# A change to a kernel

A Trainium2 kernel in raw Bass. Each change is traced through the code before it is run; then its result is given, and at the end why.

## The inputs

From the reference program:

~~~python
kernel_name = 'mk_conv_preact_d2_conv_nchw512_r2_f55387'
~~~

The reference program's inputs, by name, type and shape:

~~~text
x: float32 [16, 256, 32, 32]
L0_conv_conv_w: float32 [64, 256, 1, 1]
L0_conv_conv_b: float32 [64]
L0_conv_conv_k_w: float32 [1, 2, 1, 1]
L0_conv_conv_k_b: float32 [1]
L0_conv_conv_k2_w: float32 [1, 2, 1, 1]
L0_conv_conv_k2_b: float32 [1]
L0_conv_conv_kernel_w: float32 [25, 1, 1, 1]
L0_conv_conv_kernel_b: float32 [25]
L0_conv_conv_kernel2_w: float32 [9, 1, 1, 1]
L0_conv_conv_kernel2_b: float32 [9]
L0_conv_adap_bias: float32 [64]
L0_conv_atrous_bias: float32 [64]
L0_conv_fuse_w: float32 [256, 128, 1, 1]
L0_conv_fuse_b: float32 [256]
L1_conv_Wq: float32 [256, 256]
L1_conv_Wkv: float32 [512, 256]
L1_conv_Wout_w: float32 [256, 256]
L1_conv_Wout_b: float32 [256]
L1_conv_rel_h: float32 [31, 16]
L1_conv_rel_w: float32 [31, 16]
~~~

## The kernel

This version passes the check below. Parts that the changes do not touch are left out, as marked.

~~~python
from contextlib import ExitStack
import numpy as np
import concourse.bass as bass
from concourse import mybir
F32 = mybir.dt.float32
F32R = mybir.dt.float32r
BF16 = mybir.dt.bfloat16
ALU = mybir.AluOpType
ACT = mybir.ActivationFunctionType
AX = mybir.AxisListType
N, C, H, W = 16, 256, 32, 32
HW = H * W
HALF = HW // 2
NC2 = C // 128
CM = 64
GROUP = 8
EPS = 1e-5
BATCH = 4
ITERS = N // BATCH
PITCH = W + 2
PAIR = (H + 2) * PITCH
PADDED = (H + 4) * PITCH + 2
SPAN = H * PITCH
N1, N2 = 25, 9
SHARED = [5 * a + b for a in (0, 2, 4) for b in (0, 2, 4)]
ALONE = [t for t in range(N1) if t not in SHARED]
TAPS = ALONE + SHARED
NA = len(ALONE)
OFFSET = [(t // 5) * PITCH + t % 5 for t in TAPS]
PASSES = NA + 2 * N2
CHUNKS = [(q, min(4, PASSES - q)) for q in range(0, PASSES, 4)]
NCH = len(CHUNKS)
UCH = NA // 4
COLUMNS = 128 + CM + 2 * C + 2 + 2 * NC2
START = 1
CHMAX = max(n for _, n in CHUNKS)
WIN = 16
KEYS = WIN * WIN
IN0, IN1 = 8, 24
def tap_of(q):
    return q if q < NA + N2 else q - N2
def build(nc, x, cw_t, taps, columns, wkv, wout_t, out):
    with ExitStack() as ctx:
        def sb(name, shape, dt=F32):
            return ctx.enter_context(nc.sbuf_tensor(name, shape, dt))
        def pb(name):
            return ctx.enter_context(nc.psum_tensor(name, [128, HW], F32))
        def sem(name):
            return ctx.enter_context(nc.semaphore(name))
        xs = sb("xs", [128, N * NC2 * HW])
        fpad = sb("fpad", [128, 7 * PAIR + 4 * PITCH + 4 + SPAN])
        hl = [sb(f"hl{b}", [128, PADDED + 2], F32R) for b in range(2)]
        wdiag = [sb(f"wdiag{b}", [128, CHMAX * 128], F32R) for b in range(2)]
        uv = sb("uv", [128, 2 * HW])
        yd = [sb(f"yd{b}", [128, HW]) for b in range(2)]
        tmp = [sb(f"tmp{b}", [128, HALF]) for b in range(2)]
        cst = sb("cst", [128, COLUMNS])
        gmat, eye = cst[:, 0:128], cst[:, 128:192]
        fw, fwu = cst[:, 192:448], cst[:, 448:704]
# ... lines 60 to 69 left out
        gd = sb("gd", [128, ITERS * (N1 + N2)])
        gdi = sb("gdi", [128, N1 + N2])
        accg = sb("accg", [128, N * NC2 * 2])
        acc1 = sb("acc1", [128, N * NC2])
        acc_w = sb("acc_w", [128, N * NC2 * 4])
        mvs = sb("mvs", [128, N * NC2])
        at = sb("at", [128, NC2 * C])
# ... lines 77 to 79 left out
        junk = [fpad[:, free_p + 512 * b:free_p + 512 * (b + 1)].bitcast(BF16) for b in range(2)]
        l1 = fpad[:, 2 * PITCH + 2:2 * PITCH + 162]
# ... lines 82 to 109 left out
        pu, pv, pf, pd = pb("pu"), pb("pv"), pb("pf"), pb("pd")
# ... lines 111 to 113 left out
        s_dve = sem("dve_step")
# ... lines 115 to 130 left out
        s_gd = sem("d_values_ready")
        s_fb = sem("fusion_bias_ready")
        s_hi = sem("hi_parts_ready")
        s_hl = sem("hi_lo_ready")
        s_diag = sem("diagonals_ready")
        s_pass = sem("chunk_passed")
        s_uev, s_vev = sem("u_stored"), sem("v_stored")
        s_yd = sem("d_sums_ready")
        s_fuse = sem("fuse_half_done")
        s_tmp = sem("fused_half_in_tmp")
        s_add = sem("x1_half_ready")
        s_stat = sem("x1_statistic_done")
        s_xs = sem("x_sums_ready")
        s_tap0 = sem("first_taps_done")
        s_gdi = sem("pair_values_ready")
# ... lines 146 to 149 left out
        s_l1g = sem("x1_group_stats_done")
        s_l1e = sem("attention_part_stored")
# ... lines 152 to 156 left out
        def xh(n, c, h):
            return xs[:, bass.ds((n * NC2 + c) * HW + h * HALF, HALF)]
        def shifted(tile, base, off, parts=slice(0, 128), rows=slice(0, H)):
            full = tile[parts, bass.ds(base + off + rows.start * PITCH, (rows.stop - rows.start) * PITCH)]
            return full.rearrange("p (r c) -> p r c", c=PITCH)[:, :, 0:W]
        def image(ap):
            return ap.rearrange("p (r c) -> p r c", c=W)
        INTERIOR = 2 * PITCH + 2
        LO, HI = slice(0, 64), slice(64, 128)
# ... lines 166 to 169 left out
        def _(sp):
# ... lines 171 to 177 left out
            def store_rows(n, r0, r1):
                src = xs[:, bass.ds(n * NC2 * HW, NC2 * HW)].rearrange("p (c f) -> p c f", c=NC2)
                sp.dma_start(out_v[:, bass.ds(n * NC2, NC2), r0 * W:r1 * W],
                             src[:, :, r0 * W:r1 * W]).then_inc(s_store, 16)
            def outer_rows(i, s, j):
                sp.wait_ge(s_add, START + i * 16 + 4 * (s + 1))
                store_rows(i * BATCH + j, 0, IN0)
                store_rows(i * BATCH + j, IN1, H)
            def batch(i, last):
                outer_rows(i, 2, 0)
                outer_rows(i, 3, 1)
                if not last:
                    outer_rows(i + 1, 0, 2)
                    outer_rows(i + 1, 1, 3)
                for j in range(BATCH):
                    sp.wait_ge(s_inner, START + i * BATCH + (j + 1))
                    store_rows(i * BATCH + j, IN0, IN1)
            outer_rows(0, 0, 2)
            outer_rows(0, 1, 3)
            with sp.Fori(0, ITERS - 1) as i:
                batch(i, False)
            batch(ITERS - 1, True)
            sp.wait_ge(s_store, 16 * 3 * N)
        @block.gpsimd
        def _(pool):
# ... lines 203 to 239 left out
            def diagonals(i, m, k, fresh=False):
                j = m * NCH + k
                q0, n = CHUNKS[k]
                if not fresh:
                    pool.wait_ge(s_pass, START + i * (2 * NCH) + (j - 1))
                vals = gw[:, bass.ds((i * 2 + m) * (2 * PASSES) + 2 * q0, 2 * n)]
                pool.tensor_tensor(wdiag[j % 2][:, 0:n * 128].rearrange("p (q m) -> p q m", m=CM),
                                   eye.unsqueeze(1).to_broadcast([128, 2 * n, CM]),
                                   vals.unsqueeze(2).to_broadcast([128, 2 * n, CM]), ALU.mult).then_inc(s_diag, 1)
            def adds(i, s, j):
                for u in range(4):
                    pool.wait_ge(s_tmp, START + i * 16 + (4 * s + u + 1))
                    dst = xh(i * BATCH + j, u // 2, u % 2)
                    pool.tensor_tensor(dst, tmp[u % 2][:, :], dst, ALU.add).then_inc(s_add, 1)
            def channel_sums(i):
                pool.wait_ge(s_stat, (i + 1) * (10 * BATCH))
                sums = accg[:, bass.ds(i * 16, 16)].rearrange("p (n e) -> p n e", e=2)[:, :, 0]
                half = acc1[:, bass.ds(i * 8, 8)]
                pool.tensor_tensor(sums, sums, half, ALU.add).then_inc(s_l1, 1)
                pool.wait_ge(s_l1, i * 7 + 1)
                pool.tensor_tensor(sums, sums, mvs[:, bass.ds(i * 8, 8)], ALU.add).then_inc(s_sums, 1)
            def window_means(i):
# ... lines 262 to 276 left out
                pool.tensor_tensor(gnw.rearrange("p c j w -> p j c w"), cen,
                                   l1r.unsqueeze(3).to_broadcast([128, BATCH, NC2, 4]), ALU.mult).then_inc(s_gnw, 1)
            def batch(i, last):
                if not last:
                    for k in range(2):
                        diagonals(i + 1, 0, k)
                adds(i, 2, 0)
                adds(i, 3, 1)
                if not last:
                    for k in range(2, NCH):
                        diagonals(i + 1, 0, k)
                    for k in range(2):
                        diagonals(i + 1, 1, k)
                    adds(i + 1, 0, 2)
                    for k in range(2, 4):
                        diagonals(i + 1, 1, k)
                channel_sums(i)
                if not last:
                    for k in range(4, 6):
                        diagonals(i + 1, 1, k)
                window_means(i)
                if not last:
                    for k in range(6, NCH):
                        diagonals(i + 1, 1, k)
                    adds(i + 1, 1, 3)
# ... lines 302 to 305 left out
            adds(0, 0, 2)
            for k in range(2, NCH):
                diagonals(0, 1, k)
            adds(0, 1, 3)
            with pool.Fori(0, ITERS - 1) as i:
                batch(i, False)
            batch(ITERS - 1, True)
        @block.scalar
        def _(act):
# ... lines 315 to 342 left out
            def hi_a(i, first=False):
                if not first:
                    act.wait_ge(s_pass, START + i * (2 * NCH) - NCH)
                act.activation(hl[0][LO, 0:PADDED], fpad[LO, bass.ds((i + ITERS) * PAIR, PADDED)],
                               ACT.Copy).then_inc(s_hi, 1)
            def hi_b(i, first=False):
                if not first:
                    act.wait_ge(s_pass, START + i * (2 * NCH))
                for parts in (HI, LO):
                    act.activation(hl[1][parts, 0:PADDED], fpad[HI, bass.ds((i + ITERS) * PAIR, PADDED)],
                                   ACT.Copy).then_inc(s_hi, 1)
            def store_u(i, m):
                act.wait_ge(s_pass, START + i * (2 * NCH) + (m * NCH + UCH))
                act.activation(uv[:, 0:HW], pu[:, :], ACT.Copy).then_inc(s_uev, 1)
            def store_v(i, m):
                act.wait_ge(s_pass, START + i * (2 * NCH) + (m * NCH + NCH))
                act.activation(uv[:, HW:2 * HW], pv[:, :], ACT.Copy).then_inc(s_vev, 1)
            def fused(i, s, j, beside=None):
                for u in range(4):
                    v = 4 * s + u
                    act.wait_ge(s_fuse, START + i * 16 + (v + 1))
                    act.wait_ge(s_add, START + i * 16 + max(v - 1, 0))
                    n = i * BATCH + j
                    col = accg[:, bass.ds(n * 4 + u, 1)] if u % 2 == 0 else acc1[:, bass.ds(n * 2 + u // 2, 1)]
                    act.activation(tmp[u % 2][:, :], pf[:, (u % 2) * HALF:(u % 2 + 1) * HALF], ACT.Identity,
                                   bias=fb[:, u // 2:u // 2 + 1], accum_out=col).then_inc(s_tmp, 1)
                    if beside:
                        beside(u)
            def statistic(i, j, piece, number):
                wait, last_two = number
                if not last_two:
                    act.wait_ge(s_stat, wait)
                n = i * BATCH + j
                if piece < NC2:
                    act.activation(junk[piece % 2][:, 0:HW], xs[:, bass.ds((n * NC2 + piece) * HW, HW)], ACT.Square,
                                   bias=nwb[:, piece:piece + 1],
                                   accum_out=accg[:, bass.ds(n * 4 + (2 * piece + 1), 1)]).then_inc(s_stat, 1)
                else:
                    c, w = (piece - 2) // 4, (piece - 2) % 4
                    r, q = 4 + 8 * (w // 2), 4 + 8 * (w % 2)
                    img = image(xs[:, bass.ds((n * NC2 + c) * HW, HW)])
                    act.activation(junk[piece % 2][:, 0:KEYS].rearrange("p (r c) -> p r c", c=WIN),
                                   img[:, r:r + WIN, q:q + WIN], ACT.Copy, scale=1.0 / KEYS,
                                   accum_out=acc_w[:, bass.ds(n * 8 + (4 * c + w), 1)]).then_inc(s_stat, 1)
            def stats(i, s, j, pieces, done):
                act.wait_ge(s_add, START + i * 16 + 4 * (s + 1))
                for p in range(*pieces):
                    first = isinstance(done, int) and done + p - pieces[0] < 2
                    statistic(i, j, p, (done + (p - pieces[0] - 1), first))
            def image_p(i, m, s, j):
                store_u(i, m)
                store_v(i, m)
                fused(i, s, j)
            def first_tap1(i):
                act.wait_ge(s_yd, START + i * 4)
                act.activation(gdi[:, :], gd[:, bass.ds(i * (N1 + N2), N1 + N2)], ACT.Copy).then_inc(s_gdi, 1)
                act.wait_ge(s_gdi, i + 1)
                act.activation(image(pd[:, :]), shifted(fpad, i * PAIR, OFFSET[0]), ACT.Copy,
                               scale=gdi[:, 0:1]).then_inc(s_tap0, 1)
            def first_tap2(i):
                act.activation(image(yd[1][:, :]), shifted(fpad, i * PAIR, OFFSET[NA]), ACT.Copy,
                               scale=gdi[:, N1:N1 + 1]).then_inc(s_tap0, 1)
            def group_stats(i):
                act.wait_ge(s_l1g, i + 1)
                act.activation(l1[:, 0:16], pf[:, HALF:HALF + 16], ACT.Copy, scale=1.0 / HW).then_inc(s_l1e, 1)
            def inner_vectors(i):
                act.wait_ge(s_vec, i + 1)
                act.wait_ge(s_inner, START + i * BATCH)
                act.activation(l1[:, 104:136], pu[:, 0:32], ACT.Copy).then_inc(s_l1e, 1)
            def batch(i, last):
                done = i * 40 + 10
                if not last:
                    hi_a(i + 1)
                    first_tap1(i + 1)
                fused(i, 2, 0, lambda u: stats(i, 1, 3, (2 + u, 3 + u), done + u))
                fused(i, 3, 1, lambda u: stats(i, 1, 3, (6 + u, 7 + u), done + 4 + u))
                stats(i, 1, 3, (0, 2), done + 8)
                if not last:
                    first_tap2(i + 1)
                stats(i, 2, 0, (0, 10), done + 10)
                if not last:
                    hi_b(i + 1)
                    store_u(i + 1, 0)
                    store_v(i + 1, 0)
                    fused(i + 1, 0, 2, lambda u: stats(i, 3, 1, (2 + 2 * u, 4 + 2 * u), done + 20 + 2 * u))
                else:
                    stats(i, 3, 1, (2, 10), done + 20)
                stats(i, 3, 1, (0, 2), done + 28)
                if not last:
                    stats(i + 1, 0, 2, (0, 10), done + 30)
                    store_u(i + 1, 1)
                group_stats(i)
                if not last:
                    store_v(i + 1, 1)
                inner_vectors(i)
                if not last:
                    fused(i + 1, 1, 3)
# ... lines 440 to 447 left out
            act.wait_ge(s_atm, 1)
            act.activation(at[:, :], pd[:, 0:NC2 * C], ACT.Copy).then_inc(s_at, 1)
            store_f(ITERS - 1)
            act.wait_ge(s_gd, 1)
            first_tap1(0)
            act.wait_ge(s_gw, 6)
            first_tap2(0)
            act.wait_ge(s_hl, 2)
            act.wait_ge(s_fb, 1)
            image_p(0, 0, 0, 2)
            stats(0, 0, 2, (0, 10), 0)
            image_p(0, 1, 1, 3)
            with act.Fori(0, ITERS - 1) as i:
                batch(i, False)
            batch(ITERS - 1, True)
        @block.vector
        def _(dve):
# ... lines 465 to 471 left out
            def lo_a(i):
                dve.wait_ge(s_hi, i * 3 + 1)
                dve.tensor_tensor(hl[0][HI, 0:PADDED], fpad[LO, bass.ds((i + ITERS) * PAIR, PADDED)],
                                  hl[0][LO, 0:PADDED].bitcast(F32), ALU.subtract).then_inc(s_hl, 1)
            def lo_b(i):
                dve.wait_ge(s_hi, i * 3 + 3)
                dve.tensor_tensor(hl[1][HI, 0:PADDED], fpad[HI, bass.ds((i + ITERS) * PAIR, PADDED)],
                                  hl[1][HI, 0:PADDED].bitcast(F32), ALU.subtract).then_inc(s_hl, 1)
# ... lines 480 to 558 left out
            link(dve.tensor_tensor(fb, fb, wb, ALU.add))
            dve.tensor_tensor(fb, pf[:, 96:96 + NC2], fb, ALU.add).then_inc(s_fb, 1)
            base_steps = steps[0]
            PER = NA - 1 + 2 * (N2 - 1) - 1
            def taps(i, split_b):
                n = [0]
                def chained(ins, back):
                    n[0] += 1
                    ins.then_inc(s_dve, 1)
                    if back is not None:
                        dve.wait_ge(s_dve, i * PER + (base_steps + n[0] - back))
                base = i * PAIR
                dve.wait_ge(s_tap0, i * 2 + 1)
                acc1 = image(pd[:, :])
                acc2 = image(yd[1][:, :])
                def tap1(t, parts=slice(0, 128), dst=acc1):
                    f, g = shifted(fpad, base, OFFSET[t], parts), gdi[parts, t:t + 1]
                    return dve.scalar_tensor_tensor(out=dst, in0=f, scalar=g, in1=acc1[parts],
                                                    op0=ALU.mult, op1=ALU.add)
                def tap2(j, parts=slice(0, 128), dst=acc2):
                    f, g = shifted(fpad, base, OFFSET[NA + j], parts), gdi[parts, N1 + j:N1 + j + 1]
                    return dve.scalar_tensor_tensor(out=dst, in0=f, scalar=g, in1=acc2[parts],
                                                    op0=ALU.mult, op1=ALU.add)
                for t in range(1, NA):
                    chained(tap1(t), 0)
                    if t == 10 and split_b:
                        lo_b(i)
                dve.wait_ge(s_tap0, i * 2 + 2)
# ... lines 587 to 590 left out
                assert n[0] == PER
                dve.wait_ge(s_dve, i * PER + (base_steps + PER))
                tap2(N2 - 1, LO, image(yd[0][HI, :])).then_inc(s_yd, 1)
                tap2(N2 - 1, HI, image(yd[1][HI, :])).then_inc(s_yd, 1)
                tap1(N1 - 1, LO, image(yd[0][LO, :])).then_inc(s_yd, 1)
                dve.wait_ge(s_yd, START + i * 4 + 1)
                tap1(N1 - 1, HI, image(yd[1][LO, :])).then_inc(s_yd, 1)
            def inner_blocks(i):
                dve.wait_ge(s_l1e, START + i * 2 + 2)
                for j in range(BATCH):
                    for c in range(NC2):
                        img = image(xs[:, bass.ds(((i * BATCH + j) * NC2 + c) * HW, HW)])
                        for b in range(2):
                            rows = img[:, IN0 + 8 * b:IN0 + 8 * b + 8, IN0:IN1].rearrange("p r (b c) -> p r b c", b=2)
                            add = vec[:, c, j, 2 * b:2 * b + 2].unsqueeze(1).unsqueeze(3)
                            ins = dve.tensor_tensor(rows, rows, add.to_broadcast([128, 8, 2, 8]), ALU.add)
                    ins.then_inc(s_inner, 1)
            dve.wait_ge(s_fev, 2 * ITERS)
            taps(0, False)
            with dve.Fori(0, ITERS - 1) as i:
                lo_a(i + 1)
                taps(i + 1, True)
                inner_blocks(i)
            inner_blocks(ITERS - 1)
        @block.tensor
        def _(pe):
# ... lines 617 to 648 left out
            for k in range(ITERS):
                groups(k)
                if k == ITERS - 1:
                    pe.wait_ge(s_attw, 32)
                    for c in range(NC2):
                        for e in range(NC2):
                            mm = pe.matmul(pd[:, C * c:C * (c + 1)], wv[:, C * e + 128 * c:C * e + 128 * (c + 1)],
                                           wot[:, C * e:C * (e + 1)], start=(e == 0), stop=(e == NC2 - 1))
                    mm.then_inc(s_atm, 1)
                f_batch(k)
            def passes(i, m, between=None):
                pe.wait_ge(s_hl, i * 2 + (m + 1))
                for k, (q0, n) in enumerate(CHUNKS):
                    j = m * NCH + k
                    pe.wait_ge(s_diag, i * (2 * NCH) + (j + 1))
                    if q0 == 0:
                        pe.wait_ge(s_uev, START + i * 2 + m)
                    if q0 == NA:
                        pe.wait_ge(s_vev, START + i * 2 + m)
                        if between:
                            between()
                    dst = pu if q0 < NA else pv
                    for q in range(q0, q0 + n):
                        lhs = wdiag[j % 2][:, (q - q0) * 128:(q - q0 + 1) * 128]
                        for h in range(2):
                            rhs = shifted(hl[m], 0, OFFSET[tap_of(q)], rows=slice(16 * h, 16 * h + 16))
                            mm = pe.matmul(dst[:, h * HALF:(h + 1) * HALF], lhs, rhs,
                                           start=(q in (0, NA)), stop=(q in (NA - 1, PASSES - 1)))
                    mm.then_inc(s_pass, 1)
            def fuse(i, s, operands):
                for u in range(4):
                    pe.wait_ge(s_tmp, START + i * 16 + max(4 * s + u - 1, 0))
                    c, h = u // 2, u % 2
                    for e, (wt, y) in enumerate(operands):
                        mm = pe.matmul(pf[:, h * HALF:(h + 1) * HALF], wt[:, 128 * c:128 * (c + 1)],
                                       y[:, h * HALF:(h + 1) * HALF], start=(e == 0), stop=(e == len(operands) - 1))
                    mm.then_inc(s_fuse, 1)
            def group_product(i, units):
                pe.wait_ge(s_sums, i + 1)
                pe.wait_ge(s_tmp, START + units)
                pe.matmul(pf[:, HALF:HALF + 16], gmat, accg[:, bass.ds(i * 16, 16)],
                          start=True, stop=True).then_inc(s_l1g, 1)
            def attention(i, us):
                pe.wait_ge(s_uev, START + us)
                pe.wait_ge(s_gnw, i + 1)
                for o in range(NC2):
                    for c in range(NC2):
                        mm = pe.matmul(pu[:, 16 * o:16 * (o + 1)], at[:, C * c + 128 * o:C * c + 128 * (o + 1)],
                                       l1[:, 72 + 16 * c:72 + 16 * (c + 1)], start=(c == 0), stop=(c == NC2 - 1))
                mm.then_inc(s_vec, 1)
            def fuse_p(i, m):
                pe.wait_ge(s_uev, START + i * 2 + (m + 1))
                pe.wait_ge(s_vev, START + i * 2 + (m + 1))
                fuse(i, m, ((fwu, uv[:, 0:HW]), (fw, uv[:, HW:2 * HW])))
            def batch(i, last):
                pe.wait_ge(s_yd, START + i * 4 + 4)
                for m in range(2):
                    fuse(i, 2 + m, ((fw, yd[m]),))
                if not last:
                    pe.wait_ge(s_l1e, START + i * 2)
                    passes(i + 1, 0)
                    fuse_p(i + 1, 0)
                    passes(i + 1, 1, lambda: group_product(i, i * 16 + 20))
                else:
                    group_product(i, 16 * ITERS)
                attention(i, i * 2 + (2 if last else 4))
                if not last:
                    pe.wait_ge(s_l1e, START + i * 2 + 1)
                    fuse_p(i + 1, 1)
# ... lines 718 to 720 left out
            for m in range(2):
                passes(0, m)
                fuse_p(0, m)
            with pe.Fori(0, ITERS - 1) as i:
                batch(i, False)
            batch(ITERS - 1, True)
def kernel(**inputs):
# ... lines 728 to 753 left out
    args = [nc.dram_tensor(k, v.shape, mybir.dt.from_np(v.dtype), kind="ExternalInput").ap()
            for k, v in arrays.items()]
    out = nc.dram_tensor("out_dram", (N, C, H, W), F32, kind="ExternalOutput").ap()
# ... lines 757 to 759 left out
~~~

## The check

Each version is built for the chip and then run in the instruction-level simulator with its race detector on. The run must end, and the outputs must be finite and agree with the reference within bounds. A version can fail by a data race, a semaphore race, a deadlock, NaN or inf, wrong values, a read of memory that it has not written, or a refusal by the build. The simulator fills memory that was never written with NaN and refuses most reads of bytes that still belong to an earlier tile.

## Change 1, to the kernel above

~~~diff
--- before.py
+++ after.py
@@ -32,6 +32,7 @@
 NCH = len(CHUNKS)
 UCH = NA // 4
 COLUMNS = 128 + CM + 2 * C + 2 + 2 * NC2
+PIECES = ((2, 3, 4), (0, 5), (6, 7, 8), (1, 9))
 START = 1
 CHMAX = max(n for _, n in CHUNKS)
 WIN = 16
@@ -130,8 +131,8 @@
         s_gm = sem("pixel_means_ready")
         s_gd = sem("d_values_ready")
         s_fb = sem("fusion_bias_ready")
-        s_hi = sem("hi_parts_ready")
-        s_hl = sem("hi_lo_ready")
+        s_hi = [sem("hi_a_ready"), sem("hi_b_ready")]
+        s_hl = [sem("hi_lo_a_ready"), sem("hi_lo_b_ready")]
         s_diag = sem("diagonals_ready")
         s_pass = sem("chunk_passed")
         s_uev, s_vev = sem("u_stored"), sem("v_stored")
@@ -159,6 +160,21 @@
         def shifted(tile, base, off, parts=slice(0, 128), rows=slice(0, H)):
             full = tile[parts, bass.ds(base + off + rows.start * PITCH, (rows.stop - rows.start) * PITCH)]
             return full.rearrange("p (r c) -> p r c", c=PITCH)[:, :, 0:W]
+        def place(what, i):
+            if what == "a":
+                return i * 16 - 4 if not isinstance(i, int) or i > 0 else 0
+            if what == "D0":
+                return i * 16 + 16 if not isinstance(i, int) or i < ITERS - 1 else 4 * N - 4
+            return i * 16 + (4 if what == "b" else 8)
+        def stats_before(what, i):
+            if what == "a":
+                return i * 40 - 10 if not isinstance(i, int) or i > 0 else 0
+            if what == "D0":
+                return i * 40 + 40 if not isinstance(i, int) or i < ITERS - 1 else 10 * N - 10
+            return i * 40 + (10 if what == "b" else 20)
+        def at_least(n, expr):
+            return max(n, expr) if isinstance(expr, int) else expr
+        SLOT_OF = {"D0": 0, "D1": 1, "a": 2, "b": 3}
         def image(ap):
             return ap.rearrange("p (r c) -> p r c", c=W)
         INTERIOR = 2 * PITCH + 2
@@ -179,24 +195,28 @@
                 src = xs[:, bass.ds(n * NC2 * HW, NC2 * HW)].rearrange("p (c f) -> p c f", c=NC2)
                 sp.dma_start(out_v[:, bass.ds(n * NC2, NC2), r0 * W:r1 * W],
                              src[:, :, r0 * W:r1 * W]).then_inc(s_store, 16)
-            def outer_rows(i, s, j):
-                sp.wait_ge(s_add, START + i * 16 + 4 * (s + 1))
-                store_rows(i * BATCH + j, 0, IN0)
-                store_rows(i * BATCH + j, IN1, H)
-            def batch(i, last):
-                outer_rows(i, 2, 0)
-                outer_rows(i, 3, 1)
-                if not last:
-                    outer_rows(i + 1, 0, 2)
-                    outer_rows(i + 1, 1, 3)
+            def outer_rows(what, i):
+                sp.wait_ge(s_add, START + place(what, i) + 4)
+                store_rows(i * BATCH + SLOT_OF[what], 0, IN0)
+                store_rows(i * BATCH + SLOT_OF[what], IN1, H)
+            def inner_rows(i):
                 for j in range(BATCH):
                     sp.wait_ge(s_inner, START + i * BATCH + (j + 1))
                     store_rows(i * BATCH + j, IN0, IN1)
-            outer_rows(0, 0, 2)
-            outer_rows(0, 1, 3)
-            with sp.Fori(0, ITERS - 1) as i:
-                batch(i, False)
-            batch(ITERS - 1, True)
+            def stores(i, first=False):
+                outer_rows("a", i)
+                if not first:
+                    outer_rows("D0", i - 1)
+                outer_rows("b", i)
+                outer_rows("D1", i)
+                if not first:
+                    inner_rows(i - 1)
+            stores(0, first=True)
+            with sp.Fori(1, ITERS - 1) as i:
+                stores(i)
+            stores(ITERS - 1)
+            outer_rows("D0", ITERS - 1)
+            inner_rows(ITERS - 1)
             sp.wait_ge(s_store, 16 * 3 * N)
         @block.gpsimd
         def _(pool):
@@ -246,13 +266,12 @@
                 pool.tensor_tensor(wdiag[j % 2][:, 0:n * 128].rearrange("p (q m) -> p q m", m=CM),
                                    eye.unsqueeze(1).to_broadcast([128, 2 * n, CM]),
                                    vals.unsqueeze(2).to_broadcast([128, 2 * n, CM]), ALU.mult).then_inc(s_diag, 1)
-            def adds(i, s, j):
-                for u in range(4):
-                    pool.wait_ge(s_tmp, START + i * 16 + (4 * s + u + 1))
-                    dst = xh(i * BATCH + j, u // 2, u % 2)
-                    pool.tensor_tensor(dst, tmp[u % 2][:, :], dst, ALU.add).then_inc(s_add, 1)
+            def add(what, i, u):
+                pool.wait_ge(s_tmp, START + place(what, i) + (u + 1))
+                dst = xh(i * BATCH + SLOT_OF[what], u // 2, u % 2)
+                pool.tensor_tensor(dst, tmp[u % 2][:, :], dst, ALU.add).then_inc(s_add, 1)
             def channel_sums(i):
-                pool.wait_ge(s_stat, (i + 1) * (10 * BATCH))
+                pool.wait_ge(s_stat, stats_before("D0", i) + 10)
                 sums = accg[:, bass.ds(i * 16, 16)].rearrange("p (n e) -> p n e", e=2)[:, :, 0]
                 half = acc1[:, bass.ds(i * 8, 8)]
                 pool.tensor_tensor(sums, sums, half, ALU.add).then_inc(s_l1, 1)
@@ -276,40 +295,34 @@
                     pool.wait_ge(s_l1, i * 7 + (n + 2))
                 pool.tensor_tensor(gnw.rearrange("p c j w -> p j c w"), cen,
                                    l1r.unsqueeze(3).to_broadcast([128, BATCH, NC2, 4]), ALU.mult).then_inc(s_gnw, 1)
-            def batch(i, last):
-                if not last:
-                    for k in range(2):
-                        diagonals(i + 1, 0, k)
-                adds(i, 2, 0)
-                adds(i, 3, 1)
-                if not last:
-                    for k in range(2, NCH):
-                        diagonals(i + 1, 0, k)
-                    for k in range(2):
-                        diagonals(i + 1, 1, k)
-                    adds(i + 1, 0, 2)
-                    for k in range(2, 4):
-                        diagonals(i + 1, 1, k)
-                channel_sums(i)
-                if not last:
-                    for k in range(4, 6):
-                        diagonals(i + 1, 1, k)
-                window_means(i)
-                if not last:
-                    for k in range(6, NCH):
-                        diagonals(i + 1, 1, k)
-                    adds(i + 1, 1, 3)
+            def slot(chunks, halves, between=None):
+                for u in range(max(len(chunks), 4)):
+                    if u < len(chunks):
+                        diagonals(*chunks[u])
+                    if halves and u < 4:
+                        add(*halves, u)
+                    if between and u == 1:
+                        between()
+            def round_(i, first=False, last=False):
+                slot([(i, 1, k) for k in range(2, 6)], ("a", i))
+                slot([(i, 1, k) for k in range(6, NCH)] + ([] if last else [(i + 1, 0, k) for k in range(2)]),
+                     None if first else ("D0", i - 1))
+                slot([] if last else [(i + 1, 0, k) for k in range(2, 6)], ("b", i))
+                if not first:
+                    channel_sums(i - 1)
+                slot([] if last else [(i + 1, 0, k) for k in range(6, NCH)] + [(i + 1, 1, k) for k in range(2)],
+                     ("D1", i), None if first else lambda: window_means(i - 1))
             for k in range(NCH):
                 diagonals(0, 0, k, fresh=(k < 2))
             for k in range(2):
                 diagonals(0, 1, k)
-            adds(0, 0, 2)
-            for k in range(2, NCH):
-                diagonals(0, 1, k)
-            adds(0, 1, 3)
-            with pool.Fori(0, ITERS - 1) as i:
-                batch(i, False)
-            batch(ITERS - 1, True)
+            round_(0, first=True)
+            with pool.Fori(1, ITERS - 1) as i:
+                round_(i)
+            round_(ITERS - 1, last=True)
+            slot([], ("D0", ITERS - 1))
+            channel_sums(ITERS - 1)
+            window_means(ITERS - 1)
         @block.scalar
         def _(act):
             act.dma_start(cst[:, :], columns).then_inc(s_const, 16)
@@ -344,99 +357,94 @@
                 if not first:
                     act.wait_ge(s_pass, START + i * (2 * NCH) - NCH)
                 act.activation(hl[0][LO, 0:PADDED], fpad[LO, bass.ds((i + ITERS) * PAIR, PADDED)],
-                               ACT.Copy).then_inc(s_hi, 1)
+                               ACT.Copy).then_inc(s_hi[0], 1)
             def hi_b(i, first=False):
                 if not first:
                     act.wait_ge(s_pass, START + i * (2 * NCH))
                 for parts in (HI, LO):
                     act.activation(hl[1][parts, 0:PADDED], fpad[HI, bass.ds((i + ITERS) * PAIR, PADDED)],
-                                   ACT.Copy).then_inc(s_hi, 1)
+                                   ACT.Copy).then_inc(s_hi[1], 1)
             def store_u(i, m):
                 act.wait_ge(s_pass, START + i * (2 * NCH) + (m * NCH + UCH))
                 act.activation(uv[:, 0:HW], pu[:, :], ACT.Copy).then_inc(s_uev, 1)
             def store_v(i, m):
                 act.wait_ge(s_pass, START + i * (2 * NCH) + (m * NCH + NCH))
                 act.activation(uv[:, HW:2 * HW], pv[:, :], ACT.Copy).then_inc(s_vev, 1)
-            def fused(i, s, j, beside=None):
+            def fused(what, i, beside=None):
+                first = START + place(what, i)
+                n = i * BATCH + SLOT_OF[what]
                 for u in range(4):
-                    v = 4 * s + u
-                    act.wait_ge(s_fuse, START + i * 16 + (v + 1))
-                    act.wait_ge(s_add, START + i * 16 + max(v - 1, 0))
-                    n = i * BATCH + j
+                    act.wait_ge(s_fuse, first + (u + 1))
+                    act.wait_ge(s_add, at_least(START, first + (u - 1)))
                     col = accg[:, bass.ds(n * 4 + u, 1)] if u % 2 == 0 else acc1[:, bass.ds(n * 2 + u // 2, 1)]
                     act.activation(tmp[u % 2][:, :], pf[:, (u % 2) * HALF:(u % 2 + 1) * HALF], ACT.Identity,
                                    bias=fb[:, u // 2:u // 2 + 1], accum_out=col).then_inc(s_tmp, 1)
                     if beside:
                         beside(u)
-            def statistic(i, j, piece, number):
-                wait, last_two = number
-                if not last_two:
-                    act.wait_ge(s_stat, wait)
-                n = i * BATCH + j
+            def statistic(n, piece, q, before):
+                if not isinstance(before, int) or before + q >= 2:
+                    act.wait_ge(s_stat, before + (q - 1))
                 if piece < NC2:
-                    act.activation(junk[piece % 2][:, 0:HW], xs[:, bass.ds((n * NC2 + piece) * HW, HW)], ACT.Square,
+                    act.activation(junk[q % 2][:, 0:HW], xs[:, bass.ds((n * NC2 + piece) * HW, HW)], ACT.Square,
                                    bias=nwb[:, piece:piece + 1],
                                    accum_out=accg[:, bass.ds(n * 4 + (2 * piece + 1), 1)]).then_inc(s_stat, 1)
                 else:
                     c, w = (piece - 2) // 4, (piece - 2) % 4
-                    r, q = 4 + 8 * (w // 2), 4 + 8 * (w % 2)
+                    r, col = 4 + 8 * (w // 2), 4 + 8 * (w % 2)
                     img = image(xs[:, bass.ds((n * NC2 + c) * HW, HW)])
-                    act.activation(junk[piece % 2][:, 0:KEYS].rearrange("p (r c) -> p r c", c=WIN),
-                                   img[:, r:r + WIN, q:q + WIN], ACT.Copy, scale=1.0 / KEYS,
+                    act.activation(junk[q % 2][:, 0:KEYS].rearrange("p (r c) -> p r c", c=WIN),
+                                   img[:, r:r + WIN, col:col + WIN], ACT.Copy, scale=1.0 / KEYS,
                                    accum_out=acc_w[:, bass.ds(n * 8 + (4 * c + w), 1)]).then_inc(s_stat, 1)
-            def stats(i, s, j, pieces, done):
-                act.wait_ge(s_add, START + i * 16 + 4 * (s + 1))
-                for p in range(*pieces):
-                    first = isinstance(done, int) and done + p - pieces[0] < 2
-                    statistic(i, j, p, (done + (p - pieces[0] - 1), first))
-            def image_p(i, m, s, j):
-                store_u(i, m)
-                store_v(i, m)
-                fused(i, s, j)
-            def first_tap1(i):
-                act.wait_ge(s_yd, START + i * 4)
-                act.activation(gdi[:, :], gd[:, bass.ds(i * (N1 + N2), N1 + N2)], ACT.Copy).then_inc(s_gdi, 1)
+            def stats(what, i, u):
+                if u == 0:
+                    act.wait_ge(s_add, START + place(what, i) + 4)
+                q = sum(len(p) for p in PIECES[:u])
+                for piece in PIECES[u]:
+                    statistic(i * BATCH + SLOT_OF[what], piece, q, stats_before(what, i))
+                    q += 1
+            def first_tap2(i):
                 act.wait_ge(s_gdi, i + 1)
-                act.activation(image(pd[:, :]), shifted(fpad, i * PAIR, OFFSET[0]), ACT.Copy,
-                               scale=gdi[:, 0:1]).then_inc(s_tap0, 1)
-            def first_tap2(i):
                 act.activation(image(yd[1][:, :]), shifted(fpad, i * PAIR, OFFSET[NA]), ACT.Copy,
                                scale=gdi[:, N1:N1 + 1]).then_inc(s_tap0, 1)
             def group_stats(i):
                 act.wait_ge(s_l1g, i + 1)
-                act.activation(l1[:, 0:16], pf[:, HALF:HALF + 16], ACT.Copy, scale=1.0 / HW).then_inc(s_l1e, 1)
+                act.activation(l1[:, 0:16], pu[:, 0:16], ACT.Copy, scale=1.0 / HW).then_inc(s_l1e, 1)
             def inner_vectors(i):
                 act.wait_ge(s_vec, i + 1)
                 act.wait_ge(s_inner, START + i * BATCH)
-                act.activation(l1[:, 104:136], pu[:, 0:32], ACT.Copy).then_inc(s_l1e, 1)
-            def batch(i, last):
-                done = i * 40 + 10
+                act.activation(l1[:, 104:136], pu[:, HALF:HALF + 32], ACT.Copy).then_inc(s_l1e, 1)
+            def round_(i, first=False, last=False):
+                def slot0(u):
+                    if not first:
+                        stats("D1", i - 1, u)
+                    if u == 1 and not last:
+                        hi_a(i + 1)
+                def slot2(u):
+                    if not first:
+                        stats("D0", i - 1, u)
+                    if u == 1 and not last:
+                        hi_b(i + 1)
+                def slot3(u):
+                    stats("b", i, u)
+                    if not first and u == 1:
+                        group_stats(i - 1)
+                store_v(i, 0)
+                fused("a", i, slot0)
+                store_u(i, 1)
+                if first:
+                    for u in range(4):
+                        stats("a", i, u)
+                else:
+                    fused("D0", i - 1, lambda u: stats("a", i, u))
+                store_v(i, 1)
+                fused("b", i, slot2)
                 if not last:
-                    hi_a(i + 1)
-                    first_tap1(i + 1)
-                fused(i, 2, 0, lambda u: stats(i, 1, 3, (2 + u, 3 + u), done + u))
-                fused(i, 3, 1, lambda u: stats(i, 1, 3, (6 + u, 7 + u), done + 4 + u))
-                stats(i, 1, 3, (0, 2), done + 8)
+                    store_u(i + 1, 0)
+                fused("D1", i, slot3)
                 if not last:
                     first_tap2(i + 1)
-                stats(i, 2, 0, (0, 10), done + 10)
-                if not last:
-                    hi_b(i + 1)
-                    store_u(i + 1, 0)
-                    store_v(i + 1, 0)
-                    fused(i + 1, 0, 2, lambda u: stats(i, 3, 1, (2 + 2 * u, 4 + 2 * u), done + 20 + 2 * u))
-                else:
-                    stats(i, 3, 1, (2, 10), done + 20)
-                stats(i, 3, 1, (0, 2), done + 28)
-                if not last:
-                    stats(i + 1, 0, 2, (0, 10), done + 30)
-                    store_u(i + 1, 1)
-                group_stats(i)
-                if not last:
-                    store_v(i + 1, 1)
-                inner_vectors(i)
-                if not last:
-                    fused(i + 1, 1, 3)
+                if not first:
+                    inner_vectors(i - 1)
             act.wait_ge(s_zero, 1)
             x_sums(0)
             for k in range(1, ITERS):
@@ -448,18 +456,21 @@
             act.wait_ge(s_atm, 1)
             act.activation(at[:, :], pd[:, 0:NC2 * C], ACT.Copy).then_inc(s_at, 1)
             store_f(ITERS - 1)
-            act.wait_ge(s_gd, 1)
-            first_tap1(0)
             act.wait_ge(s_gw, 6)
             first_tap2(0)
-            act.wait_ge(s_hl, 2)
             act.wait_ge(s_fb, 1)
-            image_p(0, 0, 0, 2)
-            stats(0, 0, 2, (0, 10), 0)
-            image_p(0, 1, 1, 3)
-            with act.Fori(0, ITERS - 1) as i:
-                batch(i, False)
-            batch(ITERS - 1, True)
+            store_u(0, 0)
+            act.wait_ge(s_hl[0], 1)
+            act.wait_ge(s_hl[1], 1)
+            round_(0, first=True)
+            with act.Fori(1, ITERS - 1) as i:
+                round_(i)
+            round_(ITERS - 1, last=True)
+            fused("D0", ITERS - 1, lambda u: stats("D1", ITERS - 1, u))
+            for u in range(4):
+                stats("D0", ITERS - 1, u)
+            group_stats(ITERS - 1)
+            inner_vectors(ITERS - 1)
         @block.vector
         def _(dve):
             steps = [0]
@@ -470,13 +481,13 @@
             dve.sem_inc(s_yd, START)
             dve.sem_inc(s_inner, START)
             def lo_a(i):
-                dve.wait_ge(s_hi, i * 3 + 1)
+                dve.wait_ge(s_hi[0], i + 1)
                 dve.tensor_tensor(hl[0][HI, 0:PADDED], fpad[LO, bass.ds((i + ITERS) * PAIR, PADDED)],
-                                  hl[0][LO, 0:PADDED].bitcast(F32), ALU.subtract).then_inc(s_hl, 1)
+                                  hl[0][LO, 0:PADDED].bitcast(F32), ALU.subtract).then_inc(s_hl[0], 1)
             def lo_b(i):
-                dve.wait_ge(s_hi, i * 3 + 3)
+                dve.wait_ge(s_hi[1], i * 2 + 2)
                 dve.tensor_tensor(hl[1][HI, 0:PADDED], fpad[HI, bass.ds((i + ITERS) * PAIR, PADDED)],
-                                  hl[1][HI, 0:PADDED].bitcast(F32), ALU.subtract).then_inc(s_hl, 1)
+                                  hl[1][HI, 0:PADDED].bitcast(F32), ALU.subtract).then_inc(s_hl[1], 1)
             def group_sums(k):
                 m = mv[:, k * BATCH:(k + 1) * BATCH, :, :]
                 for js in (slice(0, 1), slice(2, 4)):
@@ -559,16 +570,14 @@
             link(dve.tensor_tensor(fb, fb, wb, ALU.add))
             dve.tensor_tensor(fb, pf[:, 96:96 + NC2], fb, ALU.add).then_inc(s_fb, 1)
             base_steps = steps[0]
-            PER = NA - 1 + 2 * (N2 - 1) - 1
-            def taps(i, split_b):
-                n = [0]
+            PER = NA + 2 * (N2 - 1) - 1
+            def taps(i, second, first_pair=False, split_a=False):
+                n = [NA if second else 0]
                 def chained(ins, back):
                     n[0] += 1
                     ins.then_inc(s_dve, 1)
-                    if back is not None:
-                        dve.wait_ge(s_dve, i * PER + (base_steps + n[0] - back))
+                    dve.wait_ge(s_dve, i * PER + (base_steps + n[0] - back))
                 base = i * PAIR
-                dve.wait_ge(s_tap0, i * 2 + 1)
                 acc1 = image(pd[:, :])
                 acc2 = image(yd[1][:, :])
                 def tap1(t, parts=slice(0, 128), dst=acc1):
@@ -579,17 +588,25 @@
                     f, g = shifted(fpad, base, OFFSET[NA + j], parts), gdi[parts, N1 + j:N1 + j + 1]
                     return dve.scalar_tensor_tensor(out=dst, in0=f, scalar=g, in1=acc2[parts],
                                                     op0=ALU.mult, op1=ALU.add)
-                for t in range(1, NA):
-                    chained(tap1(t), 0)
-                    if t == 10 and split_b:
-                        lo_b(i)
-                dve.wait_ge(s_tap0, i * 2 + 2)
+                if not second:
+                    dve.wait_ge(s_yd, START + i * 4)
+                    dve.tensor_copy(gdi[:, :], gd[:, bass.ds(i * (N1 + N2), N1 + N2)]).then_inc(s_gdi, 1)
+                    dve.wait_ge(s_gdi, i + 1)
+                    chained(dve.tensor_scalar(acc1, shifted(fpad, base, OFFSET[0]), gdi[:, 0:1], None, ALU.mult), 0)
+                    for t in range(1, NA):
+                        chained(tap1(t), 0)
+                    return
+                dve.wait_ge(s_tap0, i + 1)
                 for j in range(N2 - 1):
                     if j:
                         chained(tap2(j), 1)
                     chained(tap1(NA + j), 1)
+                    if j == 2 and split_a:
+                        lo_a(i + 1)
                 assert n[0] == PER
                 dve.wait_ge(s_dve, i * PER + (base_steps + PER))
+                if not first_pair:
+                    dve.wait_ge(s_fuse, START + place("D0", i - 1) + 4)
                 tap2(N2 - 1, LO, image(yd[0][HI, :])).then_inc(s_yd, 1)
                 tap2(N2 - 1, HI, image(yd[1][HI, :])).then_inc(s_yd, 1)
                 tap1(N1 - 1, LO, image(yd[0][LO, :])).then_inc(s_yd, 1)
@@ -606,11 +623,18 @@
                             ins = dve.tensor_tensor(rows, rows, add.to_broadcast([128, 8, 2, 8]), ALU.add)
                     ins.then_inc(s_inner, 1)
             dve.wait_ge(s_fev, 2 * ITERS)
+            def round_(i, first=False):
+                taps(i, True, first_pair=first, split_a=True)
+                lo_b(i + 1)
+                taps(i + 1, False)
+                if not first:
+                    inner_blocks(i - 1)
             taps(0, False)
-            with dve.Fori(0, ITERS - 1) as i:
-                lo_a(i + 1)
-                taps(i + 1, True)
-                inner_blocks(i)
+            round_(0, first=True)
+            with dve.Fori(1, ITERS - 1) as i:
+                round_(i)
+            taps(ITERS - 1, True)
+            inner_blocks(ITERS - 2)
             inner_blocks(ITERS - 1)
         @block.tensor
         def _(pe):
@@ -656,74 +680,82 @@
                                            wot[:, C * e:C * (e + 1)], start=(e == 0), stop=(e == NC2 - 1))
                     mm.then_inc(s_atm, 1)
                 f_batch(k)
-            def passes(i, m, between=None):
-                pe.wait_ge(s_hl, i * 2 + (m + 1))
-                for k, (q0, n) in enumerate(CHUNKS):
-                    j = m * NCH + k
-                    pe.wait_ge(s_diag, i * (2 * NCH) + (j + 1))
-                    if q0 == 0:
-                        pe.wait_ge(s_uev, START + i * 2 + m)
-                    if q0 == NA:
-                        pe.wait_ge(s_vev, START + i * 2 + m)
-                        if between:
-                            between()
-                    dst = pu if q0 < NA else pv
-                    for q in range(q0, q0 + n):
-                        lhs = wdiag[j % 2][:, (q - q0) * 128:(q - q0 + 1) * 128]
-                        for h in range(2):
-                            rhs = shifted(hl[m], 0, OFFSET[tap_of(q)], rows=slice(16 * h, 16 * h + 16))
-                            mm = pe.matmul(dst[:, h * HALF:(h + 1) * HALF], lhs, rhs,
-                                           start=(q in (0, NA)), stop=(q in (NA - 1, PASSES - 1)))
-                    mm.then_inc(s_pass, 1)
-            def fuse(i, s, operands):
-                for u in range(4):
-                    pe.wait_ge(s_tmp, START + i * 16 + max(4 * s + u - 1, 0))
-                    c, h = u // 2, u % 2
-                    for e, (wt, y) in enumerate(operands):
-                        mm = pe.matmul(pf[:, h * HALF:(h + 1) * HALF], wt[:, 128 * c:128 * (c + 1)],
-                                       y[:, h * HALF:(h + 1) * HALF], start=(e == 0), stop=(e == len(operands) - 1))
-                    mm.then_inc(s_fuse, 1)
-            def group_product(i, units):
+            def chunk(i, m, k):
+                q0, n = CHUNKS[k]
+                j = m * NCH + k
+                if k == 0:
+                    pe.wait_ge(s_hl[m], i + 1)
+                    pe.wait_ge(s_uev, START + i * 2 + m)
+                if q0 == NA:
+                    pe.wait_ge(s_vev, START + i * 2 + m)
+                pe.wait_ge(s_diag, i * (2 * NCH) + (j + 1))
+                dst = pu if q0 < NA else pv
+                for q in range(q0, q0 + n):
+                    lhs = wdiag[j % 2][:, (q - q0) * 128:(q - q0 + 1) * 128]
+                    for h in range(2):
+                        rhs = shifted(hl[m], 0, OFFSET[tap_of(q)], rows=slice(16 * h, 16 * h + 16))
+                        mm = pe.matmul(dst[:, h * HALF:(h + 1) * HALF], lhs, rhs,
+                                       start=(q in (0, NA)), stop=(q in (NA - 1, PASSES - 1)))
+                mm.then_inc(s_pass, 1)
+            def fuse(what, i, u):
+                if u == 0 and what in "ab":
+                    done = START + i * 2 + (1 if what == "a" else 2)
+                    pe.wait_ge(s_uev, done)
+                    pe.wait_ge(s_vev, done)
+                if u == 0 and what == "D1":
+                    pe.wait_ge(s_yd, START + i * 4 + 4)
+                pe.wait_ge(s_tmp, at_least(START, START + place(what, i) + (u - 1)))
+                c, h = u // 2, u % 2
+                operands = {"D0": ((fw, yd[0]),), "D1": ((fw, yd[1]),)}.get(
+                    what, ((fwu, uv[:, 0:HW]), (fw, uv[:, HW:2 * HW])))
+                for e, (wt, y) in enumerate(operands):
+                    mm = pe.matmul(pf[:, h * HALF:(h + 1) * HALF], wt[:, 128 * c:128 * (c + 1)],
+                                   y[:, h * HALF:(h + 1) * HALF], start=(e == 0), stop=(e == len(operands) - 1))
+                mm.then_inc(s_fuse, 1)
+            def group_product(i, us):
                 pe.wait_ge(s_sums, i + 1)
-                pe.wait_ge(s_tmp, START + units)
-                pe.matmul(pf[:, HALF:HALF + 16], gmat, accg[:, bass.ds(i * 16, 16)],
+                pe.wait_ge(s_uev, START + us)
+                pe.matmul(pu[:, 0:16], gmat, accg[:, bass.ds(i * 16, 16)],
                           start=True, stop=True).then_inc(s_l1g, 1)
-            def attention(i, us):
-                pe.wait_ge(s_uev, START + us)
+            def attention(i):
                 pe.wait_ge(s_gnw, i + 1)
                 for o in range(NC2):
                     for c in range(NC2):
-                        mm = pe.matmul(pu[:, 16 * o:16 * (o + 1)], at[:, C * c + 128 * o:C * c + 128 * (o + 1)],
+                        mm = pe.matmul(pu[:, HALF + 16 * o:HALF + 16 * (o + 1)],
+                                       at[:, C * c + 128 * o:C * c + 128 * (o + 1)],
                                        l1[:, 72 + 16 * c:72 + 16 * (c + 1)], start=(c == 0), stop=(c == NC2 - 1))
                 mm.then_inc(s_vec, 1)
-            def fuse_p(i, m):
-                pe.wait_ge(s_uev, START + i * 2 + (m + 1))
-                pe.wait_ge(s_vev, START + i * 2 + (m + 1))
-                fuse(i, m, ((fwu, uv[:, 0:HW]), (fw, uv[:, HW:2 * HW])))
-            def batch(i, last):
-                pe.wait_ge(s_yd, START + i * 4 + 4)
-                for m in range(2):
-                    fuse(i, 2 + m, ((fw, yd[m]),))
-                if not last:
-                    pe.wait_ge(s_l1e, START + i * 2)
-                    passes(i + 1, 0)
-                    fuse_p(i + 1, 0)
-                    passes(i + 1, 1, lambda: group_product(i, i * 16 + 20))
-                else:
-                    group_product(i, 16 * ITERS)
-                attention(i, i * 2 + (2 if last else 4))
-                if not last:
-                    pe.wait_ge(s_l1e, START + i * 2 + 1)
-                    fuse_p(i + 1, 1)
+            def slot(chunks, halves, beside=None):
+                for n in range(max(len(chunks), 4)):
+                    if n < len(chunks):
+                        chunk(*chunks[n])
+                    if halves and n < 4:
+                        fuse(*halves, n)
+                    if beside and n == 0:
+                        beside()
+            def round_(i, first=False, last=False):
+                if not first:
+                    pe.wait_ge(s_l1e, START + i * 2 - 2)
+                slot([(i, 1, k) for k in range(UCH)], ("a", i))
+                slot([(i, 1, k) for k in range(UCH, NCH)], None if first else ("D0", i - 1))
+                slot([] if last else [(i + 1, 0, k) for k in range(UCH)], ("b", i))
+                us = 2 * ITERS if last else i * 2 + 3
+                slot([] if last else [(i + 1, 0, k) for k in range(UCH, NCH)], ("D1", i),
+                     None if first else lambda: group_product(i - 1, us))
+                if not first:
+                    attention(i - 1)
             pe.wait_ge(s_fev, 2 * ITERS)
             pe.wait_ge(s_at, 1)
             pe.wait_ge(s_fb, 1)
-            for m in range(2):
-                passes(0, m)
-                fuse_p(0, m)
-            with pe.Fori(0, ITERS - 1) as i:
-                batch(i, False)
-            batch(ITERS - 1, True)
+            slot([(0, 0, k) for k in range(NCH)], None)
+            round_(0, first=True)
+            with pe.Fori(1, ITERS - 1) as i:
+                round_(i)
+            round_(ITERS - 1, last=True)
+            for u in range(4):
+                fuse("D0", ITERS - 1, u)
+            group_product(ITERS - 1, 2 * ITERS)
+            attention(ITERS - 1)
 def kernel(**inputs):
     import concourse.bacc as bacc
     from concourse.bass_utils import run_bass_kernel_spmd as run
~~~

### Trace

1. Hunks in order.
   - `PIECES` groups the ten statistic pieces.
   - `s_hi` and `s_hl` become pairs of semaphores.
   - New `place`, `stats_before`, `at_least`, `SLOT_OF` renumber `s_tmp`, `s_fuse`, `s_add`, `s_stat`.
   - SP stores in the order a(i), D0(i-1), b(i), D1(i), inner(i-1).
   - Pool: `slot`/`round_` interleave diagonals (`wdiag`) with adds (`xs`, `tmp`).
   - Scalar: units reordered, `junk[q % 2]`, `first_tap1` removed, `act.wait_ge(s_gd, 1)` removed, group statistics read from `pu` instead of `pf`.
   - Vector: first tap and `gdi` copy moved here, `PER` grows, taps split in two, new wait on `s_fuse`.
   - Tensor: `chunk`/`fuse` interleaved; group product into `pu[:, 0:16]`, attention into `pu[:, HALF:HALF+32]`.

2. Constants: NA=16, PASSES=34, NCH=9, UCH=4, ITERS=4. `place`: a(0)=0, b(0)=4, D1(0)=8, a(1)=12, D0(0)=16, b(1)=20, D1(1)=24, a(2)=28, D0(1)=32; at the end a(3)=44, D0(2)=48, b(3)=52, D1(3)=56, D0(3)=4N-4=60. Tensor, Scalar and Pool each run a, D0(i-1), b, D1, so the counts match the issue order without gaps.

3. `stats_before`: a(0)=0, b(0)=10, D1(0)=20, a(1)=30, D0(0)=40, b(1)=50, ending D1(3)=140, D0(3)=150. Scalar runs a(0), b(0) beside D1(0), then D1(0) beside a(1), a(1) beside D0(0), D0(0) beside b(1). They agree. `channel_sums(0)` waits 50, after all four images. Junk reuse: piece q waits `before + (q - 1)`, which completes the use two back; each unit has ten pieces, so parity continues.

4. Halves of `pf`: `fuse` u waits `START + place + (u - 1)` on `s_tmp`, so the evacuation two units back has read that bank. At u=0 that is the previous unit's u=2. `tmp[u % 2]` is guarded by `s_add` at `first + (u - 1)`. Both close.

5. Can the interleaving of Pool and Tensor hang? Slot a: Pool's `diagonals(i, 1, 2)` waits `s_pass` 18i+10, meaning chunk (i,1,0), issued before `fuse` a0. Diagonal (i,1,5) needs chunk (i,1,3), which precedes `fuse` a3. Slot D0: diagonal (i,1,6) needs chunk (1,4); diagonal (i+1,0,0) needs chunk (1,7), issued before `fuse` D0 u=3; diagonal (i+1,0,1) needs chunk (1,8), after which Tensor has nothing owing from that add. Slot b has the same shape. No cycle.

6. Slot D1: Tensor issues chunk (i+1,0,4), `fuse` D1 u=0, then `group_product(i-1)`, waiting on `s_sums`. Pool ran `channel_sums` before its own D1 slot, and it waits on statistics done beside b(i). `us = i*2+3` is `store_u(i+1,0)`, issued by Scalar before `fused("D1", i)`. `window_means` at u==1 needs `group_stats`, which follows Scalar's D1 u=1; Tensor can issue `fuse` D1 u=1 after the group product. Scalar's u=3 needs adds 0 and 1, done before `window_means`. Chunk (i+1,0,8) waits for a diagonal behind `window_means`, whose needs are already met. It drains.

7. `pu` reuse: group product in bank 0, attention in bank 1, written after the `store_u` count. Chunk (i+1,1,0), next to write `pu`, follows `pe.wait_ge(s_l1e, START + i * 2 - 2)`; in round 2 that is START+2, both reads for batch 0. At the tail, attention(3) waits `s_gnw` 4, behind `group_stats(3)`, which Scalar issues after `inner_vectors(2)`. `us = 2*ITERS = 8` is `store_u(3,1)`. Chunks (.,0,4..8) write only `pv`. No bank conflict.

8. `uv`: `store_u(i,1)` follows all of `fused("a")`, whose `s_fuse` waits show the reads done; `store_v(i,1)`, `store_u(i+1,0)`, `store_v(i+1,0)` likewise.

9. Vector chain: PER = 16+16-1 = 31. First part 16 increments (`tensor_scalar` plus 15), second part 8+7=15 from n=16, reaching 31. `s_tap0` gets one increment per pair and is waited at i+1. The new `tensor_scalar` reads fp32 SBUF with a pointer scalar and writes fp32 PSUM; the Trainium skill's PSUM page permits a 4-byte write by this engine.

10. `yd[0]`: `taps(i)` writes it after `s_fuse` reaches START+16i+4, D0(i-1) finished. `yd[1]`: `first_tap2(i+1)` follows all of `fused("D1", i)`. `fuse` D0(i) has no `s_yd` wait, but D1(i) waited `START + i*4 + 4` earlier on the same queue. `gdi` is overwritten after `s_yd` START+4i, and the Scalar reader of the old values is covered by `s_tap0` before those sums. Does Vector block `lo_a(i+1)`? It needs only `first_tap2(i)` and `hi_a(i+1)`, both ahead of Tensor's slot b. Fine.

11. `hl`: `hi_a(i+1)` waits on chunks (i,0,*), `hi_b(i+1)` on chunk (i,1,8); `chunk` waits `s_hl[m]` at i+1. The counts in `lo_b`, `i*2+2`, fit two increments per pair. The initial `hi_a(0)`, `lo_a(0)` calls are left out, but they go through these same definitions.

12. `inner_vectors(i)` waits `s_inner` START+4i, so `inner_blocks(i-1)` comes first; Vector runs blocks 0 and 1 in the loop, 2 and 3 at the end. Scalar issues `first_tap2(i+1)` before `inner_vectors(i-1)`, so Vector is not starved. `l1` lies in pair 0 of `fpad`; its first new write, `group_stats(0)`, comes in round 1 after D1(0) consumed the finished taps of pair 0.

13. `pd` at the start: Vector's first write follows `dve.wait_ge(s_fev, 2 * ITERS)`. Scalar copies `pd` to `at` before `store_f(ITERS - 1)`, and the skill's PSUM page gives that queue as strict FIFO. This closes, provided `store_f` (left out) is the incrementer of `s_fev`, as its place suggests.

14. Removed wait: who orders the write of `gd` before Vector's `tensor_copy(gdi, gd)`? The printed part has no `s_gd` wait left. The producer is in left-out lines. If Vector makes `gd`, the later linked chain ending in `fb` orders it. If Pool makes it, a race is possible. The printed lines do not establish a fault.

15. Stores: SP's `outer_rows` waits match `place + 4`; rows 8 to 23 wait on `s_inner`. 16 images times 3 stores still total `3 * N`.

16. Weighing: every traced count, bank and buffer closes. The riskiest new access is Vector's read of `gd` without the former `s_gd` wait, and next to it the first `pd` write, closed by `dve.wait_ge(s_fev, 2 * ITERS)`. The forecast is a pass, with a data race as the main alternative.

Verdict before the run: it passes the check (chance of passing: 74 in 100).

### Result

The version passed the check.

## Why change 1 passed

A near version failed with a data race:

~~~text
RaceCondition: Single-core race (core 0)
READ(accg) without proper synchronization with prior op WRITE(accg) which is Activation instruction #249, but this READ is only synchronized with Activation instructions through #248.
Prior Instruction I-2184 : ACT Activation wait:S[x1_statistic_done]>=127 out=[dt.bfloat16@fpad_set+9388:[[18640, 128], [1, 1024]], dt.float32@accg_set+35:[[64, 128], [1, 1]]] in=[dt.float32@xs_set+17408:[[32768, 128], [1, 1024]], dt.float32@nwb_set+1:[[2, 128], [1, 1]], 1, 0] func=ActivationFunctionType.Square  update:S[x1_statistic_done]++1
[cut]
~~~

From that version to this one:

~~~diff
--- before.py
+++ after.py
@@ -272,5 +272,5 @@
                 pool.tensor_tensor(dst, tmp[u % 2][:, :], dst, ALU.add).then_inc(s_add, 1)
             def channel_sums(i):
-                pool.wait_ge(s_stat, (i + 1) * (10 * BATCH))
+                pool.wait_ge(s_stat, stats_before("D0", i) + 10)
                 sums = accg[:, bass.ds(i * 16, 16)].rearrange("p (n e) -> p n e", e=2)[:, :, 0]
                 half = acc1[:, bass.ds(i * 8, 8)]
~~~

The one count that differs between the two versions is Pool's wait in `channel_sums`. In the old order `(i + 1) * 40` covered all four images of a batch. In the new order Scalar does D0(i-1) beside b(i), after a(i), so for batch 2 the D0 pieces are increments 121 to 130. The printed line gives `stats_before("D0", 2) + 10` = 130; the near version waited 120.

The message fits. `accg+35` is image 8, column 3, which is D0(2), piece 1. Its wait of 127 is 120 + q - 1 with q = 8, in the last group `(1, 9)`. In round 3 Pool's last b add already waits for `fused("b", 3)`, u=3, likely Activation #248; piece 1 follows as #249.

The printed part of the message does not name the reader. Pool's `sums` takes even columns only, so it is likely the matmul in `group_product(2)`, which reads columns 32 to 47 after `s_sums`. Earlier rounds likely escaped because `us = i*2+3` names `store_u(i+1, 0)`, behind those statistics on Scalar's queue. The last round's `us = 8` is `store_u(3, 1)`, before them. The rule, from code and message: the wait must count every statistic its readers consume, unless another wait of the reader already covers it, as `us = i*2+3` did in the earlier rounds.

The trace in hindsight. The forecast was right. Step 3 decided it: it traced the new order of the statistics, placed D0(0) at 40 and had `channel_sums(0)` wait 50. It did not note that `group_product` relies on this count through `s_sums`, nor that the last round lacks the later `store_u`; step 16 ranked the `gd` read as riskiest instead.

Steps 11, 13 and 14 rested on left-out lines: the initial `hi_a(0)` and `lo_a(0)` calls, `store_f` and the producer of `gd`. For the simulator the pass settles the doubts of 13 and 14: no race was reported on `pd` or `gd`. It does not show which left-out line orders them, and it settles nothing about a chip.

To carry over. When a change reorders the work that increments a counting semaphore, recompute each absolute wait from the new order, including the last round and readers on other engines that rely on that wait only through a second semaphore.
